# A change to a kernel

A Trainium2 kernel in Tile. Each change is traced through the code before it is run; then its result is given, and at the end why.

## The inputs

From the reference program:

~~~python
kernel_name = 'mk_decoder_preln_d2_seqx_r4_4db693'
~~~

The reference program's inputs, by name, type and shape:

~~~text
x: float32 [8, 256, 256]
ctx_2048: float32 [8, 256, 512]
itok_Bx1_68_817: int32 [8, 1]
L0_attn_Wq: float32 [256, 256]
L0_attn_bq: float32 [256]
L0_attn_Wk: float32 [256, 256]
L0_attn_bk: float32 [256]
L0_attn_Wv: float32 [256, 256]
L0_attn_bv: float32 [256]
L0_attn_Wo: float32 [256, 256]
L0_attn_bo: float32 [256]
L0_xattn_b: float32 [256]
L0_ffn_gate_w: float32 [256, 8]
L0_ffn_experts: float32 [8, 256, 256]
L1_attn_Wq: float32 [256, 256]
L1_attn_Wk: float32 [256, 256]
L1_attn_Wv: float32 [256, 256]
L1_attn_Wo: float32 [256, 256]
L1_xattn_Wq: float32 [256, 1024]
L1_xattn_Wkv: float32 [512, 2048]
L1_xattn_null_kv: float32 [2, 64]
L1_xattn_Wout: float32 [1024, 256]
L1_xattn_ln_scale: float32 [256]
L1_xattn_ln_bias: float32 [256]
L1_ffn_router_DE: float32 [256, 8]
L1_ffn_w1_eDF: float32 [8, 256, 704]
L1_ffn_w3_eDF: float32 [8, 256, 704]
L1_ffn_w2_eFD: float32 [8, 704, 256]
L1_ffn_ws1_DF: float32 [256, 704]
L1_ffn_ws3_DF: float32 [256, 704]
L1_ffn_ws2_FD: float32 [704, 256]
~~~

## The kernel

This version passes the check below. Parts that the changes do not touch are left out, as marked.

~~~python
import math
from contextlib import ExitStack
from functools import partial
import numpy as np
import concourse.bass as bass
import concourse.tile as tile
from concourse import mybir
from concourse._compat import with_exitstack
from concourse.masks import make_identity
F32 = mybir.dt.float32
BF16 = mybir.dt.bfloat16
I32 = mybir.dt.int32
# ... lines 13 to 15 left out
AX = mybir.AxisListType
PSUM = bass.MemoryType.PSUM
DRAM = bass.MemoryType.DRAM
P = 128
B, S, D = 8, 256, 256
NT = B * S // P
H, HD = 16, 16
HP = 32
CTX = 512
XH, XD = 16, 64
E = 8
# ... lines 27 to 30 left out
SLOTS = NT + E - 1
FIRST = 2 * FF
TILES = NT + E // 2
# ... lines 34 to 40 stand in the diff
    keep = ctx.enter_context(tc.tile_pool(name="keep", bufs=1))
    dram = ctx.enter_context(tc.tile_pool(name="dram", bufs=1, space=DRAM))
    odd_i, filled_i, rare_i = (keep.tile([P, 1], I32, name=n) for n in ("odd_i", "filled_i", "rare_i"))
# ... lines 44 to 58 left out
def beyond(ctx: ExitStack, tc: tile.TileContext, out: bass.AP, pos_i, exp_i, xs, packs, yo, stored):
    nc = tc.nc
    one = ctx.enter_context(tc.tile_pool(name="o1", bufs=1))
    work = ctx.enter_context(tc.tile_pool(name="o2", bufs=2))
    mm = ctx.enter_context(tc.tile_pool(name="omm", bufs=2, space=PSUM))
# ... lines 64 to 69 left out
        ps = mm.tile([P, 2, P], F32, tag="tr", name="tr")
# ... lines 71 to 110 left out
    for j in range(NT):
        was, more = (work.tile([P, D], F32, tag=n, name=n, bufs=4) for n in ("was", "more"))
        get = nc.sync.dma_start(was, ov[j])
        for put in stored:
            tc.add_manual_dep(get.ins, put.ins.name, landed, reason="written above")
# ... lines 116 to 126 left out
):
    nc = tc.nc
    const = ctx.enter_context(tc.tile_pool(name="const", bufs=1))
    small = ctx.enter_context(tc.tile_pool(name="small", bufs=4))
# ... lines 131 to 148 left out
    bs = wa.tile([P, 3, D], F32, name="bias")
# ... lines 150 to 172 left out
    nc.vector.tensor_reduce(
        mask2, ident.rearrange("p (g m d) -> p m g d", g=4, m=2), AX.XY, ALU.add
    )
    dens = const.tile([P, 3, NT, H], F32, name="dens")
# ... lines 177 to 187 left out
    def norm_stats(views, eps, pool, tag):
        n = len(views)
        st = pool.tile([P, 2, 6], F32, tag=f"{tag}st", name=f"{tag}st")
        mv = pool.tile([P, 2, 2], F32, tag=f"{tag}mv", name=f"{tag}mv")
        for i, v in enumerate(views):
            nc.vector.bn_stats(st[:, i, :], v)
            nc.vector.bn_aggr(mv[:, i, :], st[:, i, :])
        ve = pool.tile([P, 2], F32, tag=f"{tag}ve", name=f"{tag}ve")
        nc.vector.tensor_scalar(ve[:, :n], mv[:, :n, 1], eps, None, ALU.add)
        rs = pool.tile([P, 2], F32, tag=f"{tag}rs", name=f"{tag}rs")
        nc.gpsimd.tensor_tensor(rs[:, :n], ve[:, :n], mhalf[:, :n], ALU.pow)
        return mv, rs
    def normed(dst, src, mv, rs, i):
        return nc.vector.tensor_scalar(dst, src, mv[:, i, 0:1], rs[:, i : i + 1], ALU.subtract, ALU.mult)
    def layernorm_T(b, work, mm, bufs=2):
        xn = work.tile([P, 2, D], F32, tag="xn", name="xn", bufs=bufs)
        mv, rs = norm_stats([x[:, 2 * b + t, :] for t in range(2)], 1e-5, small, "ln")
        for t in range(2):
            last = normed(xn[:, t, :], x[:, 2 * b + t, :], mv, rs, t)
        return last, transposed(xn, work, mm, "xnT", bufs=bufs)
# ... lines 208 to 212 left out
    def transposed(rows, work, mm, tag, dst=None, bufs=2):
        ps = mm.tile([P, 2, 2 * P], F32, tag="mm", name="tr")
        for t in range(2):
            for c in range(2):
                nc.tensor.transpose(ps[:, c, t * P : (t + 1) * P], rows[:, t, c * P : (c + 1) * P], ident)
        if dst is None:
            dst = work.tile([P, 2, 2 * P], F32, tag=tag, name=tag, bufs=bufs)
        nc.scalar.copy(dst, ps)
        return dst
# ... lines 222 to 224 left out
        engine.memset(t[:, :, :, HD : HD + 1], 1.0)
        return t
    def put_values(engine_copy, v_pad, t, v):
# ... lines 228 to 235 stand in the diff
            self.kT, self.qm, self.v_pad, self.scale, self.causal, self.bias = kT, qm, v_pad, scale, causal, bias
            self.dens, self.exps = dens, {}
            self.attT = work.tile([P, 2, S], F32, tag="attT", name="attT")
# ... lines 239 to 241 left out
        def scores(self, step):
            c, kt, q0 = self.queries(step)
            n = S - q0
            st = scp.tile([P, 4, 2, S], F32, tag="sc", name="st")
            for r in range(4):
                rows = slice(HP * r, HP * r + HP)
# ... lines 248 to 254 stand in the diff
            pTs = []
            for k in range(2):
                pT = work.tile([P, 2, 2, S], F32, tag="pT", name="pT", bufs=4)
                kb = {} if self.bias is None else {"bias": self.bias[:, kt : kt + 1]}
                nc.scalar.activation(
                    pT[:, :, :, :n], st[:, 2 * k : 2 * k + 2, :, :n], AF.Exp, scale=self.scale, **kb
                )
                if self.causal:
                    nc.gpsimd.affine_select(
                        out=pT[:, :, :, :P],
                        in_=pT[:, :, :, :P],
                        compare_op=ALU.is_ge,
                        fill=0.0,
                        base=0,
                        pattern=[[0, 2], [0, 2], [1, P]],
                        channel_multiplier=-1,
                    )
                pTs.append(pT)
            self.exps[step] = pTs
        def values(self, step):
            c, kt, q0 = self.queries(step)
            if kt == 0:
                self.o, self.begun = op.tile([P, 2, S], F32, tag="o", name="o"), {}
            o, pTs = self.o, self.exps.pop(step)
            for m in range(2):
                for j in range(4):
                    made = nc.tensor.matmul(
                        o[HP * j : HP * j + HP, m, q0:],
                        self.v_pad[:, kt, 8 * c + 2 * j + m, :],
                        pTs[j // 2][:, j % 2, m, : S - q0],
# ... lines 285 to 288 left out
                    if kt == 0 and m == 0:
                        self.begun[j] = made
                    else:
                        tc.add_manual_dep(
# ... lines 293 to 300 stand in the diff
        by_q = work.tile([P, 2, n, HP], F32, tag="by_q", name="by_q")
        nc.vector.transpose(by_q.rearrange("p m n w -> p (m n w)"), o.rearrange("p m q -> p (m q)"))
        r = r.rearrange("p (m n) -> p m n", m=2)
        nc.vector.reciprocal(r, by_q[:, :, :, HD])
        both = work.tile([P, n, 2, HD], F32, tag="both", name="att")
        nc.vector.tensor_tensor(
            both.rearrange("p n m d -> p m n d"),
            by_q[:, :, :, :HD],
            r.unsqueeze(3).to_broadcast([P, 2, n, HD]),
            ALU.mult,
        )
        nc.vector.transpose(dst, both.rearrange("p n m d -> p (n m d)"))
    def rotary(qk, t, layer, work):
        qc = work.tile([P, 2 * H, HD], F32, tag="qc", name="qc")
        nc.vector.tensor_tensor(
            qc,
            qk.rearrange("p (h d) -> p h d", d=HD),
            cos[:, t, :].unsqueeze(1).to_broadcast([P, 2 * H, HD]),
            ALU.mult,
        )
        qs = work.tile([P, 2 * H, HD], F32, tag="qs", name="qs")
        if layer == 0:
            of = "p (h i s) -> p s h i"
            src, dst = qk.rearrange(of, s=2, i=HD // 2), qs.rearrange("p h (i s) -> p s h i", s=2)
            sn = sin0[:, t, :].rearrange("p (i s) -> p s i", s=2)
        else:
            of = "p (h s i) -> p s h i"
            src, dst = qk.rearrange(of, s=2, i=HD // 2), qs.rearrange("p h (s i) -> p s h i", s=2)
            sn = sin1[:, t, :].rearrange("p (s i) -> p s i", s=2)
        for s in range(2):
            nc.vector.tensor_tensor(
                dst[:, s],
                src[:, 1 - s],
                sn[:, s, :].unsqueeze(1).to_broadcast([P, 2 * H, HD // 2]),
                ALU.mult,
            )
        return qc.rearrange("p h d -> p (h d)"), qs.rearrange("p h d -> p (h d)")
    class SelfAttention:
        def __init__(self, b, layer, w, wo, bias, v_pad):
            self.b, self.layer, self.w, self.wo, self.bias, self.v_pad = b, layer, w, wo, bias, v_pad
        def load(self):
            if self.layer == 0 and self.b > 1:
# ... lines 343 to 354 stand in the diff
        def projected(self, ps, t, lo, hi):
            for c in range(2):
                product(ps, self.xnT[:, c, bass.ts(t, P)], self.w[:, c, lo:hi], c == 0, c == 1)
        def heads(self, t):
            qk = mm.tile([P, 2 * D], F32, tag="mm", name="qk")
            self.projected(qk, t, 0, 2 * D)
# ... lines 361 to 367 stand in the diff
            put_values(nc.scalar.copy, self.v_pad, t, v[:, :D])
        def begin(self):
            kT = transposed(self.qkr[:, :, D:], work, mm, "kT")
            qps = mm.tile([P, 2, S], F32, tag="mm", name="qps")
            for t in range(2):
# ... lines 373 to 385 stand in the diff
            nc.vector.tensor_tensor(xt, xt, ps, ALU.add)
    kbias = const.tile([P, B, 2], F32, name="kbias")
    mask2a = const.tile([P, B, 2], F32, name="mask2a")
    tokid = const.tile([P, 2], F32, name="tokid")
    def key_tables():
        tok_i = const.tile([P, 2], I32, name="tok_i")
        nc.gpsimd.iota(tok_i, [[P, 2]], base=0, channel_multiplier=1)
        nc.vector.tensor_copy(tokid, tok_i)
        seq = const.tile([P, B], F32, name="seq")
        nc.vector.tensor_copy(seq, seq_i)
        alive = const.tile([P, B], F32, name="alive")
        nc.vector.tensor_scalar(alive, seq, 1.0, None, ALU.is_ge)
        for t in range(2):
            hid = small.tile([P, B], F32, tag="hid", name="hid")
            nc.vector.tensor_scalar(hid, seq, tokid[:, t : t + 1], -1.0e12, ALU.is_le, ALU.mult)
            nc.vector.scalar_tensor_tensor(kbias[:, :, t], hid, keyb[:, t : t + 1], alive, ALU.add, ALU.mult)
        nc.vector.tensor_tensor(
            mask2a,
            mask2.unsqueeze(1).to_broadcast([P, B, 2]),
            alive.unsqueeze(2).to_broadcast([P, B, 2]),
            ALU.mult,
        )
    class CrossAttention:
        def __init__(self, b, v_pad):
            self.b, self.v_pad = b, v_pad
        def load(self):
            self.kT = work.tile([P, 2, S], F32, tag="memk", name="memk")
            nc.sync.dma_start(self.kT, a["ctx_T"][self.b, :D].rearrange("(c p) t -> p c t", p=P))
            self.mem = work.tile([P, 2, D], F32, tag="memv", name="memv")
            nc.sync.dma_start(self.mem, a["ctx_2048"][self.b, :, D:].rearrange("(t p) f -> p t f", p=P))
# ... lines 416 to 427 stand in the diff
            for t in range(2):
                for c in range(2):
                    nc.tensor.transpose(qps[:, c, bass.ts(t, P)], self.xn[:, t, bass.ts(c, P)], ident)
            qm = masked_queries(work, qps, mask2a[:, b, :])
            mine = dens[:, 1, 2 * b : 2 * b + 2]
            self.core = Core(self.kT, qm, self.v_pad, HD**-0.5, False, kbias[:, b, :], mine)
        def out(self):
            b = self.b
            ps = mm.tile([P, 2, D], F32, tag="mm", name="oR")
            for t in range(2):
                for c in range(2):
                    nc.tensor.transpose(ps[:, t, bass.ts(c, P)], self.core.attT[:, c, bass.ts(t, P)], ident)
            xb = x[:, 2 * b : 2 * b + 2, :]
            nc.vector.tensor_tensor(xb, xb, ps, ALU.add)
    first = ExitStack()
    pads = first.enter_context(tc.tile_pool(name="pads", bufs=1))
    padv = [padded_values(pads, f"padv{i}", engine) for i, engine in enumerate((nc.vector, nc.gpsimd))]
    work = first.enter_context(tc.tile_pool(name="aw", bufs=2))
    banks = ExitStack()
    mm = banks.enter_context(tc.tile_pool(name="amm", bufs=3, space=PSUM))
# ... lines 448 to 450 left out
    offset = pads.tile([P, D], F32, name="offset")
    def turn():
        for t in range(2):
            qc, qs = rotary(bs[:, :2, :].rearrange("p i d -> p (i d)"), t, 0, work)
            nc.vector.tensor_tensor(turned[:, t, :], qc, qs, ALU.add)
    def add_up():
        ps = mm.tile([P, 2 * D], F32, tag="mm", name="ps")[:, :D]
        bvw = work.tile([P, 2, P], F32, tag="qc", name="bvw")
        nc.vector.tensor_copy(bvw, bv.unsqueeze(2).to_broadcast([P, 2, P]))
        for c in range(2):
            nc.tensor.matmul(ps, bvw[:, c, :], wo0[:, c, :], start=c == 0, stop=c == 1)
        nc.vector.tensor_tensor(offset, bs[:, 2, :], ps, ALU.add)
    w_exp = ExitStack()
    one = w_exp.enter_context(tc.tile_pool(name="b1", bufs=1, side="right"))
    bwork = w_exp.enter_context(tc.tile_pool(name="b2", bufs=2, side="right"))
# ... lines 466 to 469 left out
    def expert_tables():
# ... lines 471 to 474 left out
        nc.gpsimd.dma_start(xs.rearrange("(s p) d -> p s d", p=P), zero.unsqueeze(1).to_broadcast([P, TILES, D]))
        nc.gpsimd.dma_start(
            ye[COMMON * P :].rearrange("(s p) d -> p s d", p=P), zero.unsqueeze(1).to_broadcast([P, TILES - COMMON, D])
        )
        nc.gpsimd.dma_start(yo.rearrange("(s p) d -> p s d", p=P), zero.unsqueeze(1).to_broadcast([P, TILES - COMMON + 1, D]))
        for e in range(E):
            nc.gpsimd.dma_start(packs[e, FF % P :, 2 * FIRST + FF // P * D :], zero[FF % P :])
    def slot_tables():
        key_i = one.tile([P, E, TOP], I32, name="key_i")
        nc.gpsimd.iota(key_i, [[1, E], [E, TOP]], base=0, channel_multiplier=0)
        key = one.tile([P, S], F32, name="key")
        nc.vector.tensor_copy(key, key_i.rearrange("p e r -> p (e r)"))
        kps = mm.tile([P, 2, 2 * P], F32, tag="mm", name="kps")
        keycol = one.tile([P, 2], F32, name="keycol")
        for h in range(2):
            nc.tensor.transpose(kps[:, h, :P], key[:, bass.ts(h, P)], ident)
        nc.vector.tensor_copy(keycol, kps[:, :, 0])
        for h in range(2):
            nc.vector.tensor_scalar(later[:, h, :], key, keycol[:, h : h + 1], None, ALU.is_gt)
        num_i = one.tile([P, S], I32, name="num_i")
        nc.gpsimd.iota(num_i, [[1, S]], base=0, channel_multiplier=0)
        nc.vector.tensor_copy(num, num_i)
# ... lines 497 to 509 stand in the diff
            lg = mm.tile([P, 2, D], F32, tag="mm", name="lg")
            for t in range(2):
# ... lines 512 to 535 stand in the diff
            nc.tensor.transpose(vps[:, bass.ts(t, P)], gt[:, t].rearrange("p b e -> p (b e)"), ident)
        v = bwork.tile([nb * E, S], F32, tag="v", name="v")
        nc.scalar.copy(v, vps)
        top = bwork.tile([nb * E, 2, TOP], F32, tag="top", name="top")
        place = bwork.tile([nb * E, TOP], U32, tag="place", name="place")
        for r in range(0, TOP, 8):
            nc.vector.max(top[:, 1, r : r + 8], v)
# ... lines 543 to 548 stand in the diff
        idx_row = bwork.tile([P, nb, S], F32, tag="idx_row", name="idx_row")
        nc.sync.dma_start(
            idx_row.rearrange("p b s -> p (b s)"), slots[0:1, :].to_broadcast([P, nb * S])
        )
        by_half = bwork.tile([2 * nb, 2, P], F32, tag="by_half", name="by_half")
        nc.sync.dma_start(by_half, slots.rearrange("k (q s) -> q k s", s=P))
        yield
        cps = mm.tile([P, 2, 2 * nb], F32, tag="mm", name="cps")
        for k in range(2):
            nc.tensor.transpose(cps[:, k, :], by_half[:, k, :], ident[: 2 * nb, : 2 * nb])
        col = bwork.tile([P, 2, 2 * nb], F32, tag="col", name="col")
        nc.vector.tensor_copy(col, cps)
        over = bwork.tile([P, 2 * nb], F32, tag="over", name="over")
        weight = bwork.tile([P, 2 * nb], F32, tag="weight", name="weight")
        apart = mybir.DependencyInfo(mybir.DependencyClass.Sync, mybir.DependencyReason.DATA)
        picks = []
        def picked(b):
            pick = bwork.tile([P, 2, S], F32, tag="pick", name="pick")
            for t in range(2):
                nc.gpsimd.tensor_scalar(pick[:, t, :], idx_row[:, b, :], tokid[:, t : t + 1], None, ALU.is_equal)
            picks.append(pick)
        picked(0)
        yield
        for b in range(nb):
            pick, put = picks[b], bwork.tile([P, 2, S], F32, tag="put", name="put")
            rps = mm.tile([P, 2, S], F32, tag="mm", name="rps")
            for c in range(2):
                for t in range(2):
                    product(rps[:, c, :], xn[:, 2 * b + t, bass.ts(c, P)], pick[:, t, :], t == 0, t == 1)
            rT = bwork.tile([P, 2, S], F32, tag="rT", name="rT")
            rows_made = nc.scalar.copy(rT, rps)
            yield
            y = mm.tile([P, 2, D], F32, tag="mm", name="y")
# ... lines 582 to 591 left out
            for h in range(2):
                q = 2 * b + h
                junk = bwork.tile([P, S], F32, tag="junk", name="junk")
                for made in (
# ... lines 596 to 605 left out
                ):
                    tc.add_manual_dep(made.ins, rows_made.ins.name, apart, reason="one entry's at a time")
# ... lines 608 to 610 left out
            ys = bwork.tile([P, 2, D], F32, tag="ys", name="ys")
# ... lines 612 to 617 left out
            back = mm.tile([P, 2, D], F32, tag="mm", name="back")
# ... lines 619 to 624 left out
    units = []
    for b in range(0, B, 2):
        for i in range(2):
            units.append(SelfAttention(b + i, 0, wqkv0, wo0, (turned, offset), padv[i]))
        for i in range(2):
            units.append(CrossAttention(b + i, padv[i]))
    wqkv1, wo1 = weights("l1_wqkv", 3 * D, None), weights("l1_wo", D, None)
    sin1 = const.tile([P, 2, HD], F32, name="sin1")
    for b in range(B):
        units.append(SelfAttention(b, 1, wqkv1, wo1, None, padv[b % 2]))
    nc8 = XH // 2
    def weights_x():
        w_exp.close()
        wd = ctx.enter_context(tc.tile_pool(name="wd", bufs=1, side="right"))
        wproj = ExitStack()
# ... lines 640 to 658 left out
    def tables_x(wd, wq_x, wout_x, nkrow, nvcol):
        wn = wd.tile([P, 2, 2, XD], F32, name="wn")
        nc.gpsimd.memset(wn, 0.0)
        for k in range(2):
            byk = work.tile([P, XH, XD], F32, tag="pT", name="byk", bufs=4)
            nc.vector.tensor_tensor(
                byk,
                wq_x[:, k, :].rearrange("p (h d) -> p h d", d=XD),
                nkrow.unsqueeze(1).to_broadcast([P, XH, XD]),
                ALU.mult,
            )
            for i in range(2):
                nc.vector.tensor_reduce(
                    wn[:, k, :, HP * i : HP * i + nc8 // 2],
                    byk.rearrange("p (c i g) d -> p i g c d", i=2, g=2)[:, i],
                    AX.X,
# ... lines 675 to 677 left out
        nc.vector.tensor_reduce(own, ident.rearrange("p (g w) -> p g w", g=2), AX.X, ALU.add)
# ... lines 679 to 681 left out
        for c in range(nc8):
            at = HP * (c % 2) + c // 2
            nc.vector.tensor_copy(nvs[:, c, at : at + XD + 1 : XD], own)
        nvw = wd.tile([P, D], F32, name="nvw")
        ps = mm.tile([P, 2, S], F32, tag="mm", name="nvw")
        for c in range(nc8):
            nc.tensor.matmul(ps[:, 0, :], nvs[:, c, :], wout_x[:, c, :], start=c == 0, stop=c == nc8 - 1)
        nc.vector.tensor_copy(nvw, ps[:, 0, :])
        hot = wd.tile([P, nc8, HP], F32, name="hot8")
        nc.gpsimd.memset(hot, 0.0)
# ... lines 692 to 759 stand in the diff
        if n == 2:
            nc.sync.dma_start(wqkv1, a["l1_wqkv"].rearrange("(c p) f -> p c f", p=P))
            nc.sync.dma_start(wo1, a["l1_wo"].rearrange("(c p) f -> p c f", p=P))
            nc.sync.dma_start(sin1, a["sin_halves"].rearrange("(t p) d -> p t d", p=P))
        if n + 2 < len(units):
            units[n + 2].load()
        for k in range(4):
            if k < 3:
# ... lines 768 to 777 stand in the diff
        opening.close()
    wn, nvw, hot8 = tables_x(wd, wq_x, wout_x, nkrow, nvcol)
    order.close()
    for t in range(2):
        units[-1].out(t)
    first.close()
    banks.close()
    banks = ExitStack()
    mm = banks.enter_context(tc.tile_pool(name="xmm", bufs=3, space=PSUM))
# ... lines 787 to 804 left out
    w_s = ExitStack()
# ... lines 806 to 809 left out
    def load_router():
        router = pool_s.tile([P, 2, E], F32, name="router")
        nc.gpsimd.dma_start(router, a["L1_ffn_router_DE"].rearrange("(c p) e -> p c e", p=P))
        shared.update(router=router, xnT=pool_s.tile([P, 2, B * S], F32, name="xnTe"))
# ... lines 814 to 817 left out
    def hidden(mid, first, n, pair, silu):
        for i in range(NFC):
# ... lines 820 to 827 left out
            yield nc.vector.tensor_tensor(mid[:fw, i, :n], sl, h3, ALU.mult)
    def hidden_shared(q, pair, silu):
        def first(h, lo):
            for c in range(2):
                nc.tensor.matmul(
                    h, shared["ws13"][:, c, lo : lo + P], shared["xnT"][:, c, bass.ts(q, 2 * S)], start=c == 0, stop=c == 1
# ... lines 834 to 838 left out
        for dst, p, q in ((t1, b12, b11), (t2, b22, t1), (t3, b22, b12), (t4, b21, t2)):
            nc.vector.tensor_tensor(dst, p, q, ALU.subtract)
        return b11, b21, b22, t4, t1, t2, t3
    def hidden_seven(q, of_w, sx, mm, pair, spare):
        mid, xnT, lo = shared["mid_s"][q % 2], shared["xnT"], 2 * S * q
# ... lines 844 to 851 left out
        def chunks(first, n):
# ... lines 853 to 858 left out
            def product_of(which, bank, fresh):
                for k in range(n):
                    made = nc.tensor.matmul(
# ... lines 862 to 874 left out
            zb = mm.tile([P, 2 * S], F32, tag="mm", name="hz")[:, : n * S]
# ... lines 876 to 915 left out
        ht = mm.tile([P, 2 * S], F32, tag="mm", name="ht")
# ... lines 917 to 925 left out
    def routed_norm(b, work):
        xn = work.tile([P, 2, D], F32, tag="y", name="xne", bufs=1)
        mv, rs = norm_stats([x[:, 2 * b + t, :] for t in range(2)], 1e-5, small, "ln")
# ... lines 929 to 936 left out
        ps = mm.tile([P, 2, D], F32, tag="mm", name="sc")
# ... lines 938 to 964 left out
        nc.gpsimd.memset(tile_of("at", E + 1, 2)[:, 0, :], 0.0)
# ... lines 966 to 982 left out
    def counted():
        hotf = route["hot"].rearrange("p j e -> p (j e)")
        counts = op.tile([P, 2 * NT * E + 1], F32, tag="o", name="counts")
# ... lines 986 to 989 left out
        nc.vector.tensor_copy(route["run"][:, NT // 2 :, :].rearrange("p j e -> p (j e)"), counts[:, :n])
        nc.vector.tensor_copy(route["before"].rearrange("p j e -> p (j e)"), counts[:, n : 2 * n])
        nc.vector.tensor_scalar(route["odd"], counts[:, 2 * n :], P - 0.5, None, ALU.is_lt)
    def null_cross_attention(phase):
        work = phase.enter_context(tc.tile_pool(name="d2", bufs=2))
        wsum = wproj.enter_context(tc.tile_pool(name="wsum", bufs=1, side="right"))
        scale = XD**-0.5
# ... lines 997 to 999 left out
                ps = mm.tile([P, 2, S], F32, tag="mm", name="fm")
# ... lines 1001 to 1082 left out
            zb = mm.tile([P, 2 * S], F32, tag="mm", name=f"{name}z")
# ... lines 1084 to 1100 left out
        def vals(v, ctxT):
            for t in range(2):
                for hh in range(0, XH, 8):
                    ps = mm.tile([P, 8, XD], F32, tag="mm", name="vps")
                    lo = (XH + hh) * XD
                    for cc in range(CTX // P):
                        product(
                            ps.rearrange("p h d -> p (h d)"),
                            ctxT[:, cc, bass.ts(t, P)],
                            wkv_x[:, cc, lo : lo + 8 * XD],
                            cc == 0,
                            cc == CTX // P - 1,
                        )
                    nc.scalar.copy(v[:, t, hh : hh + 8, :], ps)
        def null_key(xnT):
            nps = mm.tile([P, 2, S], F32, tag="mm", name="nps")
# ... lines 1117 to 1121 left out
        def weighted(kT, v, qT):
# ... lines 1123 to 1137 left out
            def sums(c, both):
                for g in range(2):
                    at = XD * g + HP * (c % 2)
# ... lines 1141 to 1157 left out
                o = mm.tile([P, 2, S], F32, tag="mm", name="ox")
# ... lines 1159 to 1175 left out
        def reciprocals(b, den, en):
# ... lines 1177 to 1180 left out
            rs = work.tile([P, nc8, S], F32, tag="rs", name="rs", bufs=1)
            for g in range(2):
                for i in range(2):
                    at = XD * g + HP * i
# ... lines 1185 to 1212 left out
        def outward(b, oT, en):
            y = work.tile([P, 2, D], F32, tag="y", name="yx", bufs=1)
            ps = mm.tile([P, 2, D], F32, tag="mm", name="wo")
# ... lines 1216 to 1221 left out
            mv, rs = norm_stats([y[:, t, :] for t in range(2)], 1e-6, small, "lx")
            for t in range(2):
                xt = x[:, 2 * b + t, :]
# ... lines 1225 to 1236 left out
        _, xnT = layernorm_T(0, work, mm, 1)
# ... lines 1238 to 1247 left out
        order = ExitStack()
        for b in range(B):
# ... lines 1250 to 1253 left out
            if more:
                _, xnT = layernorm_T(b + 1, work, mm, 1)
# ... lines 1256 to 1258 left out
            else:
# ... lines 1260 to 1264 left out
                sums = phase.enter_context(tc.tile_pool(name="sums", bufs=1, side="right"))
# ... lines 1266 to 1306 left out
        with tc.manual_schedule(engines={mybir.EngineType.PE, mybir.EngineType.DVE}):
            for i, _ in enumerate(quarter(1)):
                if i == 0:
                    xn = routed_norm(B - 1, work)
# ... lines 1311 to 1319 left out
    def token_experts(phase):
        one = phase.enter_context(tc.tile_pool(name="e1", bufs=1))
        work = phase.enter_context(tc.tile_pool(name="e2", bufs=2))
        wts = phase.enter_context(tc.tile_pool(name="e3", bufs=4))
        mm = phase.enter_context(tc.tile_pool(name="emm", bufs=4, space=PSUM))
# ... lines 1325 to 1332 left out
            ps = mm.tile([P, 2 * D], F32, tag="mm", name="out")[:, :D]
# ... lines 1334 to 1340 left out
        def joined(q, mid, i):
            xt = x[:, 4 * q + i, :]
            nc.vector.tensor_tensor(xt, xt, outward(mid, ws2, i * P), ALU.add)
# ... lines 1344 to 1349 left out
        order = ExitStack()
        order.enter_context(tc.manual_schedule(engines={mybir.EngineType.PE, mybir.EngineType.DVE}))
# ... lines 1352 to 1355 left out
        run, spare, half = route["run"], route["sums"], NT // 2
        for d in (1, 2, 4, 8):
# ... lines 1358 to 1360 left out
            run, spare = spare, run
# ... lines 1362 to 1370 left out
        tiles = one.tile([P, 2 * E], F32, name="tiles")
# ... lines 1372 to 1374 left out
        at = route["at"]
# ... lines 1376 to 1380 left out
        begin = one.tile([P, 2, E], F32, name="begin")
# ... lines 1382 to 1392 left out
        nc.vector.tensor_tensor(place, rank_in, route["before"], ALU.add)
# ... lines 1394 to 1446 left out
        def rows(t):
            xr = work.tile([P, D], F32, tag="xr", name="xr", bufs=4)
            get = nc.gpsimd.dma_start(xr, xs[bass.ts(t, P), :])
            for put in puts:
                tc.add_manual_dep(get.ins, put.ins.name, landed, reason="a tile's rows come from any token")
            return xr
# ... lines 1453 to 1467 left out
            ps = mm.tile([P, 2, 2 * P], F32, tag="mm", name="xrp")
# ... lines 1469 to 1486 left out
            ps = mm.tile([P, 2 * D], F32, tag="mm", name="out")[:, :D]
# ... lines 1488 to 1521 left out
        with tc.manual_schedule(engines={mybir.EngineType.PE, mybir.EngineType.SP}):
# ... lines 1523 to 1526 left out
        with tc.manual_schedule(engines={mybir.EngineType.PE}):
# ... lines 1528 to 1537 left out
        with tc.issue_after(last.ins), tc.manual_schedule(engines={mybir.EngineType.DVE}):
# ... lines 1539 to 1553 left out
def general(ctx: ExitStack, tc: tile.TileContext, a: dict, out: bass.AP):
    nc = tc.nc
    const = ctx.enter_context(tc.tile_pool(name="const", bufs=1))
    small = ctx.enter_context(tc.tile_pool(name="small", bufs=4))
# ... lines 1558 to 1626 left out
    def norm_stats(views, eps, pool, tag):
        n = len(views)
        st = pool.tile([P, 2, 6], F32, tag=f"{tag}st", name=f"{tag}st")
        mv = pool.tile([P, 2, 2], F32, tag=f"{tag}mv", name=f"{tag}mv")
        for i, v in enumerate(views):
            nc.vector.bn_stats(st[:, i, :], v)
            nc.vector.bn_aggr(mv[:, i, :], st[:, i, :])
        ve = pool.tile([P, 2], F32, tag=f"{tag}ve", name=f"{tag}ve")
        nc.vector.tensor_scalar(ve[:, :n], mv[:, :n, 1], eps, None, ALU.add)
        rs = pool.tile([P, 2], F32, tag=f"{tag}rs", name=f"{tag}rs")
        nc.gpsimd.tensor_tensor(rs[:, :n], ve[:, :n], mhalf[:, :n], ALU.pow)
        return mv, rs
    def normed(dst, src, mv, rs, i):
        nc.vector.tensor_scalar(dst, src, mv[:, i, 0:1], rs[:, i : i + 1], ALU.subtract, ALU.mult)
    def layernorm_T(b, work, mm):
        xn = work.tile([P, 2, D], F32, tag="xn", name="xn")
        mv, rs = norm_stats([x[:, 2 * b + t, :] for t in range(2)], 1e-5, small, "ln")
# ... lines 1644 to 1646 left out
    def transposed(rows, work, mm, tag, dst=None):
        ps = mm.tile([P, 2, 2 * P], F32, tag="mm", name="tr")
        for t in range(2):
            for c in range(2):
                nc.tensor.transpose(ps[:, c, t * P : (t + 1) * P], rows[:, t, c * P : (c + 1) * P], ident)
        if dst is None:
            dst = work.tile([P, 2, 2 * P], F32, tag=tag, name=tag)
        nc.scalar.copy(dst, ps)
        return dst
# ... lines 1656 to 1664 left out
        ps = ps_pool.tile([P, 4, P], F32, tag="mm", name="hT")
# ... lines 1666 to 1669 left out
    def attention(pad, shift, v_aug, scale, causal, pools):
        work, mm, smp, stp, op = pools
# ... lines 1672 to 1702 left out
        q0 = P if causal else 0
        n = 2 * S - q0
        def scores(h):
            c, rows = h // 4, slice(HP * (h % 4), HP * (h % 4) + shift + 1)
            st = stp.tile([P, 2 * S], F32, tag="st", name="st")
            pT = work.tile([P, 2 * S], F32, tag="pT", name="pT", bufs=4)
            nc.tensor.matmul(st[:, :S], kT[rows, c, :P], qT[rows, c, :], start=True, stop=not causal)
            if causal:
                nc.tensor.matmul(st[:, :P], identb, mask_kq, start=False, stop=True)
            nc.tensor.matmul(st[:, S:n], kT[rows, c, P:], qT[rows, c, q0:], start=True, stop=not causal)
            if causal:
                nc.tensor.matmul(st[:, S:n], identb, mask_kq, start=False, stop=True)
            nc.scalar.activation(pT[:, :n], st[:, :n], AF.Exp, scale=scale)
            return pT
        def values(h, pT):
            for t in range(2):
                tiles = range(t + 1) if causal else range(2)
                for kt in tiles:
                    at = kt * S + t * P - (q0 if kt else 0)
# ... lines 1722 to 1739 left out
    def self_attention(b, layer, w, wo, bias, pad, pools):
        work, mm = pools[:2]
        _, xnT = layernorm_T(b, work, mm)
        v_aug = work.tile([P, 2, H, HD + 1], F32, tag="v_aug", name="v_aug")
        nc.gpsimd.memset(v_aug[:, :, :, HD : HD + 1], 1.0)
        for t in range(2):
# ... lines 1746 to 1753 left out
            qk = mm.tile([P, 2 * D], F32, tag="mm", name="qk")
            projected(qk, 0, 2 * D)
            v = mm.tile([P, 2 * D], F32, tag="mm", name="v")
            projected(v[:, :D], 2 * D, 3 * D)
            nc.scalar.copy(v_aug[:, t, :, :HD], v[:, :D].rearrange("p (h d) -> p h d", d=HD))
            qc = work.tile([P, 2 * H, HD], F32, tag="qc", name="qc")
# ... lines 1760 to 1765 left out
            qs = work.tile([P, 2 * H, HD], F32, tag="qs", name="qs")
# ... lines 1767 to 1786 left out
        attT = transposed(att, work, mm, "attT")
        for t in range(2):
            ps = mm.tile([P, 2 * D], F32, tag="mm", name="ao")[:, :D]
# ... lines 1790 to 1808 left out
    def cross_attention(b, pad, pools):
        work, mm = pools[:2]
# ... lines 1811 to 1814 left out
        mv, rs = norm_stats([x[:, 2 * b + t, :] for t in range(2)], 1e-5, small, "ln")
        for t in range(2):
            heads = mem[:, t, :].rearrange("p (s h d) -> p s h d", s=2, d=HD)
# ... lines 1818 to 1834 left out
    with ExitStack() as phase:
        pads = phase.enter_context(tc.tile_pool(name="pads0", bufs=1))
# ... lines 1837 to 1850 left out
    def chosen_experts(phase):
        one = phase.enter_context(tc.tile_pool(name="b1", bufs=1))
        work = phase.enter_context(tc.tile_pool(name="b2", bufs=2))
        mm = phase.enter_context(tc.tile_pool(name="bmm", bufs=2, space=PSUM))
        acc = phase.enter_context(tc.tile_pool(name="bacc", bufs=2, space=PSUM))
        yps = phase.enter_context(tc.tile_pool(name="by", bufs=2, space=PSUM))
        sums = phase.enter_context(tc.tile_pool(name="bs", bufs=2, space=PSUM))
        xn = one.tile([P, NT, D], F32, name="xnb")
        lg = sums.tile([P, NT, E], F32, tag="sum", name="lg")
        for b in range(B):
            mv, rs = norm_stats([x[:, 2 * b + t, :] for t in range(2)], 1e-5, small, "ln")
            for t in range(2):
                normed(xn[:, 2 * b + t, :], x[:, 2 * b + t, :], mv, rs, t)
            xnT = transposed(xn[:, 2 * b : 2 * b + 2, :], work, mm, "xnT")
# ... lines 1865 to 1871 left out
        gt = one.tile([P, 2, B, E], F32, name="gt")
        for it in range(8):
            cs = sums.tile([P, B, E], F32, tag="sum", name="cs")
            for t in range(2):
                nc.tensor.matmul(cs, ones, g[:, :, t, :], start=t == 0, stop=t == 1)
            rc = work.tile([P, B, E], F32, tag="rc", name="rc")
            nc.vector.reciprocal(rc, cs)
            nc.vector.tensor_tensor(g, g, rc.unsqueeze(2).to_broadcast([P, B, 2, E]), ALU.mult)
            rsum = work.tile([P, B, 2], F32, tag="rsum", name="rsum")
            nc.vector.tensor_reduce(rsum, g, AX.X, ALU.add)
            rr = work.tile([P, B, 2], F32, tag="rr", name="rr")
# ... lines 1883 to 1898 left out
        slots = dram.tile([2, B * S], F32, name="slots")
# ... lines 1900 to 1913 left out
        key = one.tile([P, S], F32, name="key")
        nc.vector.tensor_copy(key, key_i.rearrange("p e r -> p (e r)"))
        kps = mm.tile([P, 2, 2 * P], F32, tag="mm", name="kps")
# ... lines 1917 to 1949 left out
            rps = mm.tile([P, 2, S], F32, tag="mm", name="rps")
# ... lines 1951 to 1979 left out
    with ExitStack() as phase:
        pads = phase.enter_context(tc.tile_pool(name="pads1", bufs=1))
# ... lines 1982 to 1988 left out
        work = phase.enter_context(tc.tile_pool(name="d2", bufs=2))
        mm = phase.enter_context(tc.tile_pool(name="dmm", bufs=2, space=PSUM))
        smp = phase.enter_context(tc.tile_pool(name="dsm", bufs=2, space=PSUM))
        stp = phase.enter_context(tc.tile_pool(name="dst", bufs=2, space=PSUM))
# ... lines 1993 to 2044 left out
                    ps = mm.tile([P, 2, S], F32, tag="mm", name="fm")
# ... lines 2046 to 2061 left out
                    ps = mm.tile([P, 8, XD], F32, tag="mm", name="vps")
# ... lines 2063 to 2077 left out
                ns = mm.tile([P, 2 * S], F32, tag="mm", name="ns")[:, :XH]
# ... lines 2079 to 2092 left out
            tps = mm.tile([P, 4 * S], BF16, tag="mm", name="tps")
# ... lines 2094 to 2098 left out
            nps = mm.tile([P, 2 * S], F32, tag="mm", name="nps")[:, :S]
# ... lines 2100 to 2143 left out
                on = work.tile([P, 2, P], F32, tag="on", name="on")
                for t in range(2):
                    divided(on[:, t, :], o[:, t], 2, XD)
                ops = mm.tile([P, 2 * S], F32, tag="mm", name="ops")[:, :S]
# ... lines 2148 to 2152 left out
                ps = mm.tile([P, 2 * D], F32, tag="mm", name="wo")[:, :D]
# ... lines 2154 to 2166 left out
    def token_experts(phase):
        one = phase.enter_context(tc.tile_pool(name="e1", bufs=1))
        work = phase.enter_context(tc.tile_pool(name="e2", bufs=2))
        wts = phase.enter_context(tc.tile_pool(name="e3", bufs=2))
        mm = phase.enter_context(tc.tile_pool(name="emm", bufs=2, space=PSUM))
        hp = phase.enter_context(tc.tile_pool(name="eh", bufs=2, space=PSUM))
        sums = phase.enter_context(tc.tile_pool(name="es", bufs=1, space=PSUM))
# ... lines 2174 to 2188 left out
        xn = one.tile([P, NT, D], F32, name="xne")
        xnT = one.tile([P, 2, B * S], F32, name="xnTe")
# ... lines 2191 to 2225 left out
        counts = sums.tile([P, 2, NT, E], F32, tag="count", name="counts")
        count, before = counts[:, 0], counts[:, 1]
# ... lines 2228 to 2360 left out
~~~

## The check

Each version is built for the chip and then run in the instruction-level simulator with its race detector on. The run must end, and the outputs must be finite and agree with the reference within bounds. A version can fail by a data race, a semaphore race, a deadlock, NaN or inf, wrong values, a read of memory that it has not written, or a refusal by the build. The simulator fills memory that was never written with NaN and refuses most reads of bytes that still belong to an earlier tile. Tile gives a tile its slot at its first write; tiles of one tag take their slots in the order in which the code first writes them, while other ready work may be reordered; a deadlock over slots is found when the kernel is built. The race detector takes semaphore waits and drains, with what follows from them, as order. Queue order serves between TensorE's matmuls and transposes, except in the row-tile case below; on another engine it does not order a compute instruction's write after an earlier compute instruction's read, whatever the distance. It also counts as data races, when nothing orders them, two engines on one PSUM bank and 32-partition quadrant, reads included; two matmuls from different row tiles of one tiling mode into one bank and quadrant; and two Pool instructions in which different Q7 cores both read or both write the same 16 partitions, the cores being counted from each operand's start partition. A wait on an engine's compute instruction covers its earlier compute instructions. Most reads of SBUF or PSUM bytes last written under another tensor's name are refused, padding included.

## Change 1, to the kernel above

~~~diff
--- before.py
+++ after.py
@@ -34,7 +34,7 @@
 COMMON = NT + 1
 PAIRED = NT - E // 2
 NEG = -1.0e30
-SOON = 60
+PINNED = {mybir.EngineType.PE, mybir.EngineType.DVE, mybir.EngineType.Activation}
 @with_exitstack
 def decoder(ctx: ExitStack, tc: tile.TileContext, a: dict, out: bass.AP):
     nc = tc.nc
@@ -228,8 +228,8 @@
         engine_copy(v_pad[:, t, :, :HD], v.rearrange("p (h d) -> p h d", d=HD))
     def masked_queries(work, ps, masks):
         qm = work.tile([P, 2, 2, S], F32, tag="qm", name="qm")
-        nc.vector.tensor_scalar(qm[:, :, 0, :], ps, masks[:, 0:1], None, ALU.mult)
-        nc.scalar.activation(qm[:, :, 1, :], ps, AF.Copy, scale=masks[:, 1:2])
+        nc.vector.tensor_scalar(qm[:, 0], ps, masks[:, 0:1], None, ALU.mult)
+        nc.scalar.activation(qm[:, 1], ps, AF.Copy, scale=masks[:, 1:2])
         return qm
     class Core:
         def __init__(self, kT, qm, v_pad, scale, causal, bias, dens):
@@ -248,7 +248,7 @@
                 nc.tensor.matmul(
                     st[:, r, :, :n],
                     self.kT[rows, c, bass.ts(kt, P)],
-                    self.qm[rows, c, :, q0:],
+                    self.qm[rows, :, c, q0:],
                     start=True,
                     stop=True,
                 )
@@ -293,8 +293,7 @@
                             made.ins, self.begun[j].ins.name, after, reason="it clears the bank's marks"
                         )
             if kt:
-                with tc.high_priority(offset=SOON):
-                    divided_T(self.attT[:, c, :], o, self.dens[:, c, :])
+                divided_T(self.attT[:, c, :], o, self.dens[:, c, :])
     after = mybir.DependencyInfo(mybir.DependencyClass.NoSync, mybir.DependencyReason.DATA)
     def divided_T(dst, o, r):
         n = S // HP
@@ -343,12 +342,12 @@
                 load_x(self.b)
             if self.layer == 1:
                 pack(self.b)
+        def stats(self):
+            self.mv, self.rs = norm_stats([x[:, 2 * self.b + t, :] for t in range(2)], 1e-5, small, "ln")
         def norm(self):
-            with tc.high_priority(offset=SOON):
-                self.xn = work.tile([P, 2, D], F32, tag="xn", name="xn")
-                mv, rs = norm_stats([x[:, 2 * self.b + t, :] for t in range(2)], 1e-5, small, "ln")
-                for t in range(2):
-                    self.head = normed(self.xn[:, t, :], x[:, 2 * self.b + t, :], mv, rs, t)
+            self.xn = work.tile([P, 2, D], F32, tag="xn", name="xn")
+            for t in range(2):
+                self.head = normed(self.xn[:, t, :], x[:, 2 * self.b + t, :], self.mv, self.rs, t)
         def rows(self):
             self.xnT = transposed(self.xn, work, mm, "xnT")
             self.qkr = work.tile([P, 2, 2 * D], F32, tag="qkr", name="qkr")
@@ -361,7 +360,11 @@
             qc, qs = rotary(qk, t, self.layer, work)
             if self.bias is not None:
                 nc.gpsimd.tensor_tensor(qc, qc, self.bias[0][:, t, :], ALU.add)
-            (nc.vector if t else nc.gpsimd).tensor_tensor(self.qkr[:, t, :], qc, qs, ALU.add)
+            if not t:
+                nc.gpsimd.tensor_tensor(self.qkr[:, t, :], qc, qs, ALU.add)
+            self.parts = qc, qs
+        def joined(self):
+            nc.vector.tensor_tensor(self.qkr[:, 1, :], *self.parts, ALU.add)
         def vals(self, t):
             v = mm.tile([P, 2 * D], F32, tag="mm", name="v")
             self.projected(v[:, :D], t, 2 * D, 3 * D)
@@ -373,13 +376,15 @@
                 for c in range(2):
                     nc.tensor.transpose(qps[:, c, bass.ts(t, P)], self.qkr[:, t, bass.ts(c, P)], ident)
             qm = masked_queries(work, qps, mask2)
+            if self.bias is not None:
+                for t in range(2):
+                    xt = x[:, 2 * self.b + t, :]
+                    nc.gpsimd.tensor_tensor(xt, xt, self.bias[1], ALU.add)
             mine = dens[:, 2 * self.layer, 2 * self.b : 2 * self.b + 2]
             self.core = Core(kT, qm, self.v_pad, 1.0 / math.sqrt(HD), self.layer == 1, None, mine)
         def out(self, t):
             b, attT = self.b, self.core.attT
             xt = x[:, 2 * b + t, :]
-            if self.bias is not None:
-                nc.gpsimd.tensor_tensor(xt, xt, self.bias[1], ALU.add)
             ps = mm.tile([P, 2 * D], F32, tag="mm", name="ao")[:, :D]
             for c in range(2):
                 product(ps, attT[:, c, bass.ts(t, P)], self.wo[:, c, :], c == 0, c == 1)
@@ -416,12 +421,12 @@
         def vals(self):
             for t in range(2):
                 put_values(nc.gpsimd.tensor_copy, self.v_pad, t, self.mem[:, t, :])
+        def stats(self):
+            self.mv, self.rs = norm_stats([x[:, 2 * self.b + t, :] for t in range(2)], 1e-5, small, "ln")
         def norm(self):
-            with tc.high_priority(offset=SOON):
-                self.xn = work.tile([P, 2, D], F32, tag="xn", name="xnx")
-                mv, rs = norm_stats([x[:, 2 * self.b + t, :] for t in range(2)], 1e-5, small, "ln")
-                for t in range(2):
-                    normed(self.xn[:, t, :], x[:, 2 * self.b + t, :], mv, rs, t)
+            self.xn = work.tile([P, 2, D], F32, tag="xn", name="xnx")
+            for t in range(2):
+                normed(self.xn[:, t, :], x[:, 2 * self.b + t, :], self.mv, self.rs, t)
         def begin(self):
             b = self.b
             qps = mm.tile([P, 2, S], F32, tag="mm", name="qpsx")
@@ -497,13 +502,12 @@
     def chosen_experts(b0, nb):
         xn = bwork.tile([P, 2 * nb, D], F32, tag="xnb", name="xnb")
         g = bwork.tile([P, nb, 2, E], F32, tag="g", name="g")
-        def normed_rows(b):
-            with tc.high_priority(offset=SOON):
-                mv, rs = norm_stats([x[:, 2 * (b0 + b) + t, :] for t in range(2)], 1e-5, small, "ln")
-                for t in range(2):
-                    normed(xn[:, 2 * b + t, :], x[:, 2 * (b0 + b) + t, :], mv, rs, t)
-        normed_rows(0)
-        yield
+        for b in range(nb):
+            mv, rs = norm_stats([x[:, 2 * (b0 + b) + t, :] for t in range(2)], 1e-5, small, "ln")
+            yield
+            for t in range(2):
+                normed(xn[:, 2 * b + t, :], x[:, 2 * (b0 + b) + t, :], mv, rs, t)
+            yield
         for b in range(nb):
             xnT = transposed(xn[:, 2 * b : 2 * b + 2, :], work, mm, "xnT")
             yield
@@ -512,24 +516,21 @@
                 for c in range(2):
                     product(lg[:, t, :E], xnT[:, c, bass.ts(t, P)], gate[:, c, :], c == 0, c == 1)
             nc.vector.tensor_scalar(g[:, b], lg[:, :, :E], 1e-6, None, ALU.max)
-            if b + 1 < nb:
-                normed_rows(b + 1)
             yield
         gt = bwork.tile([P, 2, nb, E], F32, tag="gt", name="gt")
         for it in range(8):
             cs = mm.tile([P, nb, E], F32, tag="mm", name="cs")
             for t in range(2):
                 product(cs, ones, g[:, :, t, :], t == 0, t == 1)
-            with tc.high_priority(offset=SOON):
-                rc = bwork.tile([P, nb, E], F32, tag="rc", name="rc")
-                nc.vector.reciprocal(rc, cs)
-                nc.vector.tensor_tensor(g, g, rc.unsqueeze(2).to_broadcast([P, nb, 2, E]), ALU.mult)
-                rsum = bwork.tile([P, nb, 2], F32, tag="rsum", name="rsum")
-                nc.vector.tensor_reduce(rsum, g, AX.X, ALU.add)
-                rr = bwork.tile([P, nb, 2], F32, tag="rr", name="rr")
-                nc.vector.reciprocal(rr, rsum)
-                dst = gt.rearrange("p t b e -> p b t e") if it == 7 else g
-                nc.vector.tensor_tensor(dst, g, rr.unsqueeze(3).to_broadcast([P, nb, 2, E]), ALU.mult)
+            rc = bwork.tile([P, nb, E], F32, tag="rc", name="rc")
+            nc.vector.reciprocal(rc, cs)
+            nc.vector.tensor_tensor(g, g, rc.unsqueeze(2).to_broadcast([P, nb, 2, E]), ALU.mult)
+            rsum = bwork.tile([P, nb, 2], F32, tag="rsum", name="rsum")
+            nc.vector.tensor_reduce(rsum, g, AX.X, ALU.add)
+            rr = bwork.tile([P, nb, 2], F32, tag="rr", name="rr")
+            nc.vector.reciprocal(rr, rsum)
+            dst = gt.rearrange("p t b e -> p b t e") if it == 7 else g
+            nc.vector.tensor_tensor(dst, g, rr.unsqueeze(3).to_broadcast([P, nb, 2, E]), ALU.mult)
             yield
         vps = mm.tile([nb * E, S], F32, tag="mm", name="vps")
         for t in range(2):
@@ -543,6 +544,7 @@
             nc.vector.max_index(place[:, r : r + 8], top[:, 1, r : r + 8], v)
             if r + 8 < TOP:
                 nc.vector.match_replace(v, top[:, 1, r : r + 8], v, NEG)
+                yield
         nc.vector.tensor_copy(top[:, 0, :], place)
         slots = dram.tile([2, nb * S], F32, name=f"slots{b0}")
         nc.sync.dma_start(slots.rearrange("k (q r) -> q k r", r=TOP), top)
@@ -692,68 +694,74 @@
         for i in range(2):
             nc.gpsimd.memset(hot.rearrange("p c w -> p (c w)")[:, HP * i : nc8 * HP : 2 * HP + 1], 1.0)
         return wn, nvw, hot
-    sides = {(n, k): [] for n in range(len(units)) for k in range(4)}
-    def beside(n, k, *made):
-        if n >= 0:
-            sides[n, k] += made
-    ex = [chosen_experts(2 * i, 2) for i in range(B // 2)]
-    def experts_at(i, n, *counts):
-        for k, m in enumerate(counts):
-            beside(n, k, *[lambda: next(ex[i], None)] * m)
+    plan = {}
+    def beside(n, k, at, *made):
+        plan.setdefault((n, k), []).append((at, made))
+    def run(n, k, early):
+        for at, made in sorted(plan.get((n, k), ()), key=lambda p: p[0]):
+            if (at == EARLY) == early:
+                for one_made in made:
+                    one_made()
+    EARLY = 0
     for n, u in enumerate(units):
         if u.__class__ is SelfAttention:
-            beside(n - 2, 2, u.norm)
-            beside(n - 1, 0, partial(u.heads, 0), partial(u.heads, 1))
-            beside(n - 1, 1, partial(u.vals, 0), partial(u.vals, 1))
-            beside(n - 1, 2, u.begin)
-            beside(n - 2, 3, u.rows)
-            if u.layer:
-                beside(n + 1, 2, partial(u.out, 0)) if n + 1 < len(units) else None
-                beside(n + 1, 3, partial(u.out, 1)) if n + 1 < len(units) else None
-            else:
-                beside(n + 1, 0, partial(u.out, 0), partial(u.out, 1))
-    for n, u in enumerate(units):
-        if u.__class__ is CrossAttention:
-            beside(n - 1, 0, u.norm)
-            beside(n - 1, 1, u.vals)
-            beside(n - 1, 2, u.begin)
-            beside(n + 1, 0 if n == 15 else 2, u.out)
-    beside(0, 1, add_up)
-    beside(3, 3, slot_tables)
-    for i in range(3):
-        n = 4 * i + 5
-        experts_at(i, n, 2, 2, 1, 1)
-        experts_at(i, n + 1, *((1, 2, 2, 2) if i == 2 else (1, 1, 1, 1)))
-        experts_at(i, n + 2, *((0, 1, 0, 0) if i == 2 else (0, 1, 1, 1)))
-        if i < 2:
-            experts_at(i, n + 3, 1, 0, 0, 1)
-            experts_at(i, n + 4, 0, 1, 1, 1)
-            experts_at(i, n + 5, 0, 1, 1, 1)
+            beside(n - 2, 1, 80, u.stats)
+            beside(n - 2, 2, EARLY, u.norm)
+            beside(n - 2, 2, 30, u.rows)
+            beside(n - 2, 3, 30, partial(u.heads, 0))
+            beside(n - 1, 0, 30, partial(u.heads, 1))
+            beside(n - 1, 1, 20, u.joined)
+            beside(n - 1, 1, 30, partial(u.vals, 0))
+            beside(n - 1, 1, 60, u.begin)
+            beside(*((n, 0, 40) if u.layer else (n - 1, 2, 30) if n % 4 else (n - 1, 3, 40)), partial(u.vals, 1))
+            for t in range(2):
+                beside(n + 1, *((2 + t, 40) if u.layer else (0, 20 + t)), partial(u.out, t))
         else:
-            experts_at(i, n + 3, 1, 1, 1, 1)
-            experts_at(i, n + 4, 0, 1, 1, 1)
-    experts_at(3, 16, 1, 1, 1, 1)
-    experts_at(3, 17, 1, 2, 2, 2)
-    experts_at(3, 18, 1, 1, 1, 0)
-    experts_at(3, 19, 0, 1, 1, 2)
-    experts_at(3, 20, 1, 2, 0, 0)
-    units[0].norm()
-    opening = ExitStack()
-    opening.enter_context(tc.issue_after(units[0].head.ins))
-    turn()
-    order = ExitStack()
-    order.enter_context(tc.manual_schedule(engines={mybir.EngineType.PE}))
-    units[0].rows()
-    for t in range(2):
-        units[0].heads(t)
-        units[0].vals(t)
-    units[1].norm()
+            beside(n - 1, 0, 80, u.stats, u.vals)
+            beside(n - 1, 1, EARLY, u.norm)
+            beside(n - 1, 1, 60, u.begin)
+            beside(n + 1, *((2, 40) if n % 4 == 2 else (0, 20)), u.out)
+    beside(0, 2, 40, add_up)
+    beside(3, 3, 50, slot_tables)
+    begun = (-1, 3, 80), (0, 0, EARLY), (0, 0, 80), (0, 1, EARLY)
+    pieces = begun + (
+        (0, 3, 40), (1, 0, 70), (1, 2, 40), (1, 3, 40),
+        (2, 0, 70), (2, 1, 45), (2, 2, 10), (2, 2, 70), (2, 3, 70), (3, 0, 70), (3, 1, 45), (3, 2, 70),
+        (3, 3, 10), (4, 0, EARLY), (4, 0, 85), (4, 1, EARLY),
+        (4, 2, 70), (4, 3, 10), (5, 1, 10), (5, 2, 15), (5, 3, 10), (6, 1, 10), (6, 2, 15),
+    )
+    sooner = pieces[:-6] + ((4, 3, 35), (5, 0, 50), (5, 1, 35), (5, 2, 50), (5, 3, 50), (6, 0, 50))
+    soonest = begun + (
+        (0, 1, 65), (0, 2, 35), (0, 2, 50), (0, 3, 50),
+        (1, 0, 45), (1, 1, 10), (1, 1, 70), (1, 2, 70), (1, 3, 35), (1, 3, 70), (2, 0, 35), (2, 0, 70),
+        (2, 1, 10), (2, 2, EARLY), (2, 2, 85), (2, 3, EARLY),
+        (3, 0, 70), (3, 1, 10), (3, 2, 35), (3, 3, 35), (3, 3, 50), (4, 0, 50), (4, 1, 10),
+    )
+    ex = [chosen_experts(2 * i, 2) for i in range(B // 2)]
+    for i, made in enumerate(ex):
+        for n, k, at in (pieces, pieces, sooner, soonest)[i]:
+            beside(4 * i + 4 + n, k, at, partial(next, made, None))
     for u in units[:2]:
-        u.load()
-    key_tables()
-    units[0].begin()
-    units[1].rows()
-    units[0].core.scores(0)
+        u.stats()
+        u.norm()
+        if u is units[0]:
+            opening = ExitStack()
+            opening.enter_context(tc.issue_after(u.head.ins))
+            turn()
+            order = ExitStack()
+            order.enter_context(tc.manual_schedule(engines=PINNED))
+        u.rows()
+        u.heads(0)
+        if u is units[0]:
+            u.vals(0)
+            u.heads(1)
+            u.joined()
+            u.vals(1)
+            for v in units[:2]:
+                v.load()
+            key_tables()
+            u.begin()
+            u.core.scores(0)
     for n, u in enumerate(units):
         if n == 1:
             expert_tables()
@@ -768,10 +776,10 @@
                 u.core.scores(k + 1)
             elif n + 1 < len(units):
                 units[n + 1].core.scores(0)
+            run(n, k, True)
             u.core.values(k)
-            for made in sides[n, k]:
-                made()
-            if (n, k) == (20, 3):
+            run(n, k, False)
+            if (n, k) == (20, 1):
                 for left in ex:
                     assert next(left, None) is None
                 wd, ctxs, wproj, wkv_x, wq_x, wout_x, nkrow, nvcol, lns, lnb = weights_x()
~~~

### Trace

1. The hunks in order.
 - `SOON` gives way to `PINNED` (PE, DVE, Activation).
 - `qm` becomes indexed [P, mask, chunk, S], and the scores operand follows.
 - `high_priority` is removed from `divided_T`, the norms and the expert loop.
 - `norm` splits into `stats` and `norm`.
 - `heads` keeps `self.parts`, and `joined` does the t=1 add on DVE.
 - The offset add to `x` moves from `out` to `begin` on Pool.
 - `chosen_experts` gets more yields.
 - `sides` becomes `plan`/`run`, sorted by `at`. The opening is rewritten, and the final check moves from (20,3) to (20,1).

2. `qm`: is every byte written and read under the same layout? Writes are `qm[:, 0]` and `qm[:, 1]`, each [P,2,S] like `ps`. The read `self.qm[rows, :, c, q0:]` gives [32, 2, n], matching `st[:, r, :, :n]`. Mask 0 remains m=0. Closed.

3. Piece counts: does each generator run to its end? The assertion `next(left, None) is None` also accepts a plain yield, so the counts must be right.
 - The old lists give each generator 21 calls.
 - The new norms add three yields (four instead of one).
 - The `match_replace` loop, with TOP = 256/8 = 32, yields at r = 0, 8, 16 and adds three. The target is 27.
 - `pieces` has 4+4+8+4+7 = 27. `sooner` has 21+6 = 27. `soonest` has 4+4+8+4+7 = 27.
 - The last `soonest` entry is (16+4, 1, 10) = (20,1), where the assertion stands.
 Counts agree.

4. Data order on `x`.
 - Cross outputs for pair i land at (4i+3,2,40) and (4i+4,0,20). The expert stats read at (4i+3,3,80) and (4i+4,0,80), both later.
 - Layer 1 stats of batch 6 (unit 22) stand at (20,1,80), after the last expert piece at (20,1,10). Batch 4 (unit 20) stands at (18,1,80), after (18,0,50).
 - The Pool add in `begin` at (n-1,1,60) follows the unit's norm and precedes `out` at (n+1,0,20). Tile tracks these accesses.
 Order holds.

5. `self.parts`: can `qc`/`qs` be displaced before `joined`? For unit 1, `heads(1)` is at (0,0,30), `joined` at (0,1,20), and `add_up`, which takes tag `qc`, at (0,2,40). For later units the next `heads(0)` is at (n-1,3,30) or later, after `joined` at (n-1,1,20). In the opening, `joined` follows `heads(1)` directly. `self.parts` holds the t=1 pair, since `heads(1)` runs last. Closed.

6. Tag `xnT` in pool `aw`: how many tiles live together? `aw` has bufs=2, and `transposed(..., bufs=2)` passes `bufs=bufs`. The tag is shared by `rows` (`transposed(self.xn, work, mm, "xnT")`) and by the experts (`transposed(xn[:, 2 * b : 2 * b + 2, :], work, mm, "xnT")`).
 A unit's tile starts at (n-2,2,30). Its last reader is `vals(1)`, whose `projected` reads `self.xnT`; for layer 1 it stands at `(n, 0, 40)`.
 - unit 16: (14,2,30) to (16,0,40)
 - unit 17: (15,2,30) to (17,0,40)
 - unit 18: (16,2,30) to (18,0,40)
 Layer 1 alone therefore fills both slots for much of each unit.

7. Expert tiles in the ordinary case. Call 5 is the transpose for b=0, 6 its `lg`, 7 the transpose for b=1, 8 its `lg`. For i=0 they stand at (4,3,40), (5,0,70), (5,2,40), (5,3,40). Unit 5's `vals(1)` is at (4,2,30), and the next `rows` is unit 8's at (6,2,30). No third tile exists. For i=2 the calls fall at (12,3,40) through (13,3,40), before unit 16's `rows` at (14,2,30). These close.

8. Expert tiles for i=3, base 16, by `soonest`: call 5 at (16,1,65), 6 at (16,2,35), 7 at (16,2,50), 8 at (16,3,50).
 - Call 5 at (16,1,65): unit 16's tile was released after (16,0,40), so the expert tile takes that slot. Unit 17 holds the other.
 - Unit 18's `rows` at (16,2,30): both slots are held, by unit 17 and by call 5's tile. Its ScalarE copy waits. Does this already lock? The PE transposes do not wait for that copy, and PE goes on to call 6's `lg` matmuls. Their `xnT` was copied earlier, and the three-slot PSUM tag has room if its earlier readers finish. The slot is released and the copy proceeds. This one closes.
 - Call 7 at (16,2,50): slots are held by unit 17 until (17,0,40) and unit 18 until (18,0,40). `nc.scalar.copy(dst, ps)` is the tile's first write and needs a third slot.

9. Can unit 17's last reader run before call 7's copy? That reader is the PE product of `vals(1)` at (17,0,40). PE is in `PINNED`, so its instructions keep code order. Call 8 at (16,3,50) stands ahead of it, and its `product(lg[:, t, :E], xnT[:, c, bass.ts(t, P)], ...)` reads exactly the tile whose copy is waiting. PE stops there. The Activation order is pinned too: unit 17's exponentials behind the copy also wait, and `values(0)` of unit 17 on PE needs them before (17,0,40). The cycle is copy, then unit 17's release, then PE past call 8, then the copy.

10. Could reordering or a different slot choice escape? Unit 18's tile is first written before call 7's in code order, and its last reader is later still. No other slot exists. Had the expert copy gone before unit 18's, same-tag order would be broken. Both transposes, the tag, bufs and the plan are printed.

11. Remaining places: `xnb` of pair i+2 is first written at (4i+12,0), after pair i ends at (4i+10,2,15), so two slots suffice. `qkr` of unit n+1 is first written after `rows` at (n-1,2,30), past `begin` of n at (n-1,1,60). `EARLY` is assigned before any call of `run`. None adds a fault.

12. Weighing: layouts, counts and data order hold. The third live `xnT` tile at unit 16 blocks on every schedule that respects the PE pin, and slot deadlocks are found when the kernel is built, before values are compared. The forecast is a deadlock.

Verdict before the run: it deadlocks (chance of passing: 8 in 100).

### Result

The version deadlocked.

~~~text
DeadlockException: Deadlock detected!
Tile xnT_3596 (needed by I-3597, InstTensorCopy from kernel.py::220) is waiting for a slot of tag 'xnT' (without tag= or offset=, a tile's tag is its name) of pool 'aw' (bufs=2); all of that tag's slots are held by xnT_3329, xnT_3578.
If the tiles on a line above must be live at the same time, raise bufs= for their tag or give some of them another tag.
  line 2365, in kernel: with tile.TileContext(nc) as tc:
~~~

## Trying a fix

Steps 8 and 9 found it: the `xnT` copy of line 220 for xnT_3596 is call 7's; xnT_3329 is unit 17's tile and xnT_3578 unit 18's. Unit 17's last reader must precede that copy; `(n, 0, 40) if u.layer` puts it later.

~~~diff
--- before.py
+++ after.py
@@ -714,5 +714,5 @@
             beside(n - 1, 1, 30, partial(u.vals, 0))
             beside(n - 1, 1, 60, u.begin)
-            beside(*((n, 0, 40) if u.layer else (n - 1, 2, 30) if n % 4 else (n - 1, 3, 40)), partial(u.vals, 1))
+            beside(n - 1, *((2, 30) if n % 4 else (3, 40)), partial(u.vals, 1))
             for t in range(2):
                 beside(n + 1, *((2 + t, 40) if u.layer else (0, 20 + t)), partial(u.out, t))
~~~

Unit 17's `vals(1)` now stands at (16,2,30), inserted before unit 18's `rows` and kept there by the stable sort. Unit 18 takes that slot; call 7 takes call 5's, free after call 6. Units 16 and 17 overlap only until (15,3,40), with no expert transpose there. The pad's previous user has finished. The risk is a fault in left-out lines that this deadlock hid, such as a slot of the expert tail. Chance of passing: 85 in 100.

The patched version read memory that it had not written, or went out of bounds.

~~~text
RuntimeError: Attempt to read data for sbuf tensor offset_138 (id: 32) accessed memory that's uninitialized
~~~

### A second try, on top of the first

The run gets past the build with no slot deadlock: the first fault is gone, and another that it hid now shows. The message names offset_138, the [P, D] tile `offset`, read while uninitialized. Its only printed writer is `add_up`, planned at (0,2,40). The change moved `nc.gpsimd.tensor_tensor(xt, xt, self.bias[1], ALU.add)` from `out` into `begin`. Unit 0's `u.begin()` stands in the opening, and unit 1's at (0,1,60). Both precede the write in code order, so Tile has no earlier write for them to wait on. Step 4 placed the add against `x` only. A repair has to write `offset` before the first `begin`. Calling `add_up` after `key_tables()` covers both units and keeps the moved add in `begin`.

~~~diff
--- before.py
+++ after.py
@@ -722,5 +722,4 @@
             beside(n - 1, 1, 60, u.begin)
             beside(n + 1, *((2, 40) if n % 4 == 2 else (0, 20)), u.out)
-    beside(0, 2, 40, add_up)
     beside(3, 3, 50, slot_tables)
     begun = (-1, 3, 80), (0, 0, EARLY), (0, 0, 80), (0, 1, EARLY)
@@ -761,4 +760,5 @@
                 v.load()
             key_tables()
+            add_up()
             u.begin()
             u.core.scores(0)
~~~

`offset` is then written before both reads, and Tile adds the waits. `bvw` takes a `qc` slot after unit 0's `joined` and before unit 1's `heads(0)`; its two matmuls free it. The `mm` tile is read at once, so three slots do. The risk is that `wo0` or `bv` is loaded in left-out code after this point; likely both are loaded earlier. A value fault that no run has yet reached remains possible. Chance of passing: 86 in 100.

The patched version passed the check.

The run confirms both patches together, in the check and not on a chip; the build had already got past the deadlock with the first alone. The patch cures both faults. It gives up the later place of layer 1's `vals(1)` and the place of `add_up` among unit 0's steps. "Unit 17's last reader must precede that copy" holds only under the shared tag: a tag for the experts' tiles is another place to mend. "A repair has to write `offset` before the first `begin`" holds only while the add stays in `begin`: moving the add back to `out` would also put it after `add_up`. That `wo0` and `bv` load earlier was a guess about left-out lines.

## Why change 1 failed

A tag's tiles share its `bufs` slots, taken at first write in code order; the stated check gives this rule. Before the change, layer 1's `rows` at (n-2,3) and `vals(1)` at (n-1,1) kept two units' tiles apart.

Tile orders a read after writes that stand earlier in the code, so an operand's first write must precede its first read there. Before the change the add stood in `out` at (1,0), after `add_up` at (0,1).

On a chip. The build stops while the instructions are being ordered, so no program exists and nothing reaches a chip.

The trace in hindsight. The forecast was right, by the right cause. Steps 6, 8 and 9 decided it.

Step 12, that "data order hold", is false. The places that step 11 lists do hold, but its list of remaining places leaves out the read of `offset`. Step 4 checked only the norm and `out` around the moved add, not who writes its other operand. The deadlock stopped the build first; the run of the first try then reported that read as uninitialized memory. The patched version lacks it, since `add_up` stands before unit 0's `begin`.

The recounts of 27 pieces hold. The deadlock agrees with step 10, which found no escape by reordering.

To carry over. When prefetch steps are replanned under pinned engines, list first write and last read of every tile sharing a tag, helper calls from other generators included, and count those alive at once. When an operation moves earlier, or a writer of one of its operands moves later, find the first writer of each operand and see that it still stands before the read.
